# Spline weight reconstruction reworked: per-half-row cubics evaluated by short matmuls and merged under a byte mask

A Trainium2 kernel in Tile, reviewed for correctness before it was run.

## The reference

~~~python
import numpy as np
import jax
import jax.numpy as jnp
def _softmax(x, axis=-1):
    return jax.nn.softmax(x, axis=axis)
def _gelu(x):
    return jax.nn.gelu(x, approximate=True)
def _silu(x):
    return jax.nn.silu(x)
def _sigmoid(x):
    return jax.nn.sigmoid(x)
def _layernorm(x, axis=-1, eps=1e-05):
    m = jnp.mean(x, axis=axis, keepdims=True)
    v = jnp.var(x, axis=axis, keepdims=True)
    return (x - m) / jnp.sqrt(v + eps)
def _scatter_add(tgt, idx, src, axis=0):
    return tgt.at[idx].add(src)
def _segment_sum(src, seg, n):
    return jax.ops.segment_sum(src, seg, n)
kernel_name = 'mk_seq_preln_d1_jaxref_r8_788ef5'
def setup_inputs(seed: int=0):
    np.random.seed(seed)
    _w = jnp.asarray
    def _L0_attn_setup():
        import jax, jax.numpy as jnp
        import numpy as np
        DIM = 256
        N_HEADS = 16
        HEAD_DIM = DIM // N_HEADS
        WINDOW = 32
        B, S = (2, 256)
        key = jax.random.key(seed)
        kx, kq, kk, kv, ko = jax.random.split(key, 5)
        bound = 1.0 / np.sqrt(DIM)
        x = jax.random.normal(kx, (B, S, DIM), dtype=jnp.float32)
        wq = jax.random.uniform(kq, (DIM, DIM), jnp.float32, -bound, bound)
        wk = jax.random.uniform(kk, (DIM, DIM), jnp.float32, -bound, bound)
        wv = jax.random.uniform(kv, (DIM, DIM), jnp.float32, -bound, bound)
        wo = jax.random.uniform(ko, (DIM, DIM), jnp.float32, -bound, bound)
        return {'x': x, 'wq': wq, 'wk': wk, 'wv': wv, 'wo': wo}
    _L0_attn_in = _L0_attn_setup()
    def _L0_ffn_setup():
        import jax, jax.numpy as jnp
        import numpy as np
        HIDDEN = 256
        INTER = 1024
        COMPRESSION = 128.9
        def _n_ctrl(out_size, in_size):
            return max(16, int(out_size * in_size / COMPRESSION))
        def _catmull_rom_grid(n_ctrl, n_samples):
            t = np.linspace(0.0, n_ctrl - 1.0, n_samples, dtype=np.float64)
            i = np.clip(np.floor(t).astype(np.int64), 0, n_ctrl - 2)
            f = (t - i).astype(np.float32)
            idx = np.stack([np.clip(i + k, 0, n_ctrl - 1) for k in (-1, 0, 1, 2)], axis=0)
            return (jnp.asarray(idx.astype(np.int32)), jnp.asarray(f))
        def spline_reconstruct(control_points, out_size, in_size):
            n = out_size * in_size
            idx, f = _catmull_rom_grid(control_points.shape[0], n)
            p0, p1, p2, p3 = (control_points[idx[0]], control_points[idx[1]], control_points[idx[2]], control_points[idx[3]])
            f2 = f * f
            f3 = f2 * f
            w = 0.5 * (2.0 * p1 + (p2 - p0) * f + (2.0 * p0 - 5.0 * p1 + 4.0 * p2 - p3) * f2 + (3.0 * p1 - p0 - 3.0 * p2 + p3) * f3)
            return w.reshape(out_size, in_size)
        key = jax.random.key(seed)
        k0, k1, k2, k3 = jax.random.split(key, 4)
        hidden_states = jax.random.normal(k0, (4, 256, HIDDEN), dtype=jnp.float32)
        gate_cp = jax.random.normal(k1, (_n_ctrl(INTER, HIDDEN),), dtype=jnp.float32) * 0.02
        up_cp = jax.random.normal(k2, (_n_ctrl(INTER, HIDDEN),), dtype=jnp.float32) * 0.02
        down_cp = jax.random.normal(k3, (_n_ctrl(HIDDEN, INTER),), dtype=jnp.float32) * 0.02
        return {'hidden_states': hidden_states, 'gate_cp': gate_cp, 'up_cp': up_cp, 'down_cp': down_cp}
    _L0_ffn_in = _L0_ffn_setup()
    _d = {'L0_attn_x': _L0_attn_in['x'], 'L0_attn_wq': _L0_attn_in['wq'], 'L0_attn_wk': _L0_attn_in['wk'], 'L0_attn_wv': _L0_attn_in['wv'], 'L0_attn_wo': _L0_attn_in['wo'], 'L0_ffn_gate_cp': _L0_ffn_in['gate_cp'], 'L0_ffn_up_cp': _L0_ffn_in['up_cp'], 'L0_ffn_down_cp': _L0_ffn_in['down_cp']}
    _x0 = _d['L0_attn_x']
    _d['L0_attn_x'] = jax.random.normal(jax.random.fold_in(jax.random.key(seed), 1), (16, 256, 256), dtype=_x0.dtype)
    del _x0
    return _d
def reference(L0_attn_x, L0_attn_wq, L0_attn_wk, L0_attn_wv, L0_attn_wo, L0_ffn_gate_cp, L0_ffn_up_cp, L0_ffn_down_cp):
    def _L0_attn_ref(x, wq, wk, wv, wo):
        import jax, jax.numpy as jnp
        import numpy as np
        DIM = 256
        N_HEADS = 16
        HEAD_DIM = DIM // N_HEADS
        WINDOW = 32
        B, S = (2, 256)
        b, s, d = x.shape
        scale = HEAD_DIM ** (-0.5)
        q = (x @ wq.T).reshape(b, s, N_HEADS, HEAD_DIM)
        k = (x @ wk.T).reshape(b, s, N_HEADS, HEAD_DIM)
        v = (x @ wv.T).reshape(b, s, N_HEADS, HEAD_DIM)
        scores = jnp.einsum('bihd,bjhd->bhij', q, k) * scale
        idx = jnp.arange(s)
        mask = idx[None, :] - idx[:, None] > WINDOW // 2
        scores = jnp.where(mask[None, None, :, :], -jnp.inf, scores)
        attn = jax.nn.softmax(scores, axis=-1)
        out = jnp.einsum('bhij,bjhd->bihd', attn, v).reshape(b, s, d)
        return out @ wo.T
    def _L0_ffn_ref(hidden_states, gate_cp, up_cp, down_cp):
        import jax, jax.numpy as jnp
        import numpy as np
        HIDDEN = 256
        INTER = 1024
        COMPRESSION = 128.9
        def _n_ctrl(out_size, in_size):
            return max(16, int(out_size * in_size / COMPRESSION))
        def _catmull_rom_grid(n_ctrl, n_samples):
            t = np.linspace(0.0, n_ctrl - 1.0, n_samples, dtype=np.float64)
            i = np.clip(np.floor(t).astype(np.int64), 0, n_ctrl - 2)
            f = (t - i).astype(np.float32)
            idx = np.stack([np.clip(i + k, 0, n_ctrl - 1) for k in (-1, 0, 1, 2)], axis=0)
            return (jnp.asarray(idx.astype(np.int32)), jnp.asarray(f))
        def spline_reconstruct(control_points, out_size, in_size):
            n = out_size * in_size
            idx, f = _catmull_rom_grid(control_points.shape[0], n)
            p0, p1, p2, p3 = (control_points[idx[0]], control_points[idx[1]], control_points[idx[2]], control_points[idx[3]])
            f2 = f * f
            f3 = f2 * f
            w = 0.5 * (2.0 * p1 + (p2 - p0) * f + (2.0 * p0 - 5.0 * p1 + 4.0 * p2 - p3) * f2 + (3.0 * p1 - p0 - 3.0 * p2 + p3) * f3)
            return w.reshape(out_size, in_size)
        gate_w = spline_reconstruct(gate_cp, INTER, HIDDEN)
        up_w = spline_reconstruct(up_cp, INTER, HIDDEN)
        down_w = spline_reconstruct(down_cp, HIDDEN, INTER)
        gate = jnp.einsum('bsh,ih->bsi', hidden_states, gate_w)
        up = jnp.einsum('bsh,ih->bsi', hidden_states, up_w)
        inter = jax.nn.silu(gate) * up
        return jnp.einsum('bsi,hi->bsh', inter, down_w)
    x = L0_attn_x
    x = x + _L0_attn_ref(_layernorm(x, axis=-1), L0_attn_wq, L0_attn_wk, L0_attn_wv, L0_attn_wo)
    x = x + _L0_ffn_ref(_layernorm(x, axis=-1), L0_ffn_gate_cp, L0_ffn_up_cp, L0_ffn_down_cp)
    return x
_drawn_inputs = setup_inputs
def setup_inputs(seed=0):
    import zlib
    import numpy as np
    out = dict(_drawn_inputs(seed))
    spreads = {}
    factors = {'L0_attn_wq': 4.059, 'L0_attn_wk': 3.93, 'L0_ffn_up_cp': 3.12, 'L0_ffn_down_cp': 3.291}
    for name, (base, spread) in spreads.items():
        noise = np.random.default_rng([zlib.crc32(name.encode()), seed]).standard_normal(out[name].shape)
        drawn = base * np.exp(spread * noise) if base else spread * noise
        out[name] = jnp.asarray(drawn.astype(out[name].dtype))
    for name, factor in factors.items():
        out[name] = (out[name] * factor).astype(out[name].dtype)
    return out
~~~

## The kernel before

This version passed the check below.

~~~python
from contextlib import ExitStack
import numpy as np
import concourse.bass as bass
import concourse.tile as tile
from concourse import mybir
from concourse.masks import make_identity
from concourse._compat import with_exitstack
F32 = mybir.dt.float32
BF16 = mybir.dt.bfloat16
AF = mybir.ActivationFunctionType
ALU = mybir.AluOpType
AX = mybir.AxisListType
PSUM = bass.MemoryType.PSUM
P = 128
B, S, DIM = 16, 256, 256
H, HD = 16, 16
G = 4
LOOK = 16
INTER = 1024
EPS = 1e-5
NEG = -1e30
NROW = 1024
NTAP = 6
N_CTRL = 2033
JB = S + LOOK - P
HB = P // 2
I1 = P - LOOK
W1 = S - I1
M0 = P - LOOK
W0 = JB + HB + LOOK
def spline_basis():
    t = np.linspace(0.0, N_CTRL - 1.0, NROW * 256, dtype=np.float64)
    i = np.clip(np.floor(t).astype(np.int64), 0, N_CTRL - 2)
    f = (t - i).astype(np.float32).astype(np.float64).reshape(NROW, 256)
    r = np.arange(NROW)
    start = 2 * r - r // 64 - 1
    s = i.reshape(NROW, 256) - start[:, None]
    assert s.min() >= 0 and s.max() + 3 < NTAP
    f2, f3 = f * f, f * f * f
    four = (
        0.5 * (-f + 2.0 * f2 - f3),
        0.5 * (2.0 - 5.0 * f2 + 3.0 * f3),
        0.5 * (f + 4.0 * f2 - 3.0 * f3),
        0.5 * (-f2 + f3),
    )
    out = np.zeros((NROW, NTAP, 256), np.float32)
    rr, cc = np.meshgrid(r, np.arange(256), indexing="ij")
    for j, v in enumerate(four):
        out[rr, s + j, cc] = v
    assert not out[:, NTAP - 1, :P].any() and not out[:, 0, P:].any()
    return out
class InOrder:
    def __init__(self, tc, engine):
        self.tc, self.engine = tc, engine
    def __getattr__(self, name):
        fn = getattr(self.engine, name)
        def call(*args, **kwargs):
            return self.tc.keep_in_program_order(fn(*args, **kwargs))
        return call
@with_exitstack
def block_kernel(
    ctx: ExitStack,
    tc: tile.TileContext,
    x: bass.AP,
    wqT: bass.AP,
    wkT: bass.AP,
    wvT: bass.AP,
    woT: bass.AP,
    cps: bass.AP,
    basis: bass.AP,
    out: bass.AP,
):
    nc = tc.nc
    pe, dve, act, pool, sp = (
        InOrder(tc, e) for e in (nc.tensor, nc.vector, nc.scalar, nc.gpsimd, nc.sync)
    )
    const = ctx.enter_context(tc.tile_pool(name="const", bufs=1))
    sb = ctx.enter_context(tc.tile_pool(name="sb", bufs=2))
    sb1 = ctx.enter_context(tc.tile_pool(name="sb1", bufs=1))
    sb3 = ctx.enter_context(tc.tile_pool(name="sb3", bufs=3))
    sb4 = ctx.enter_context(tc.tile_pool(name="sb4", bufs=4))
    sb6 = ctx.enter_context(tc.tile_pool(name="sb6", bufs=6))
    sbx = ctx.enter_context(tc.tile_pool(name="sbx", bufs=10))
    dr = ctx.enter_context(tc.tile_pool(name="dr", bufs=2, space=bass.MemoryType.DRAM))
    ps_s = ctx.enter_context(tc.tile_pool(name="ps_s", bufs=1, space=PSUM))
    ps_f = ctx.enter_context(tc.tile_pool(name="ps_f", bufs=2, space=PSUM))
    ps_m = ctx.enter_context(tc.tile_pool(name="ps_m", bufs=2, space=PSUM))
    xs = {}
    def load_x(b, engine):
        xs[b] = sbx.tile([P, 2, DIM], F32, tag="x", name=f"x{b}")
        engine.dma_start(xs[b], x[b].rearrange("(c p) d -> p c d", p=P))
    bases = {}
    def load_basis(tt):
        bases[tt] = sb3.tile([P, NTAP, 256], F32, tag="basis", name=f"basis{tt}")
        act.dma_start(bases[tt], basis[tt * P : (tt + 1) * P])
    load_x(0, sp)
    w_in = {}
    for nm, src in (("q", wqT), ("k", wkT), ("v", wvT), ("o", woT)):
        t = const.tile([P, 2, DIM], F32, tag=f"w{nm}", name=f"w{nm}")
        act.dma_start(t, src.rearrange("(kc p) o -> p kc o", p=P))
        w_in[nm] = t
    cpw = const.tile([P, NROW // P, NTAP * 3], F32, tag="cpw", name="cpw")
    sp.dma_start(cpw, cps)
    load_x(1, sp)
    for tt in range(3):
        load_basis(tt)
    load_x(2, sp)
    ident = const.tile([P, P], F32, tag="ident", name="ident")
    make_identity(nc, ident)
    neghalf = const.tile([P, 2], F32, tag="neghalf", name="neghalf")
    pool.memset(neghalf, -0.5)
    mask0 = const.tile([P, JB], F32, tag="mask0", name="mask0")
    mask1 = const.tile([P, S], F32, tag="mask1", name="mask1")
    masks = (mask0, mask1)
    NQK = 3
    qks = [
        const.tile([P, 2, G, S], F32, tag=f"qk{i}", name=f"qk{i}") for i in range(NQK)
    ]
    vs = [
        const.tile([P, 2, H, 32], F32, tag=f"v{i}", name=f"v{i}") for i in range(NQK)
    ]
    ident2 = const.tile([P, 64], F32, tag="ident2", name="ident2")
    def scores_and_values(i):
        pool.memset(qks[i][:, 1], -1.0)
        pool.memset(vs[i], 0.0)
        pool.memset(vs[i][:, :, :, HD : HD + 1], 1.0)
    def constants():
        for t, n, first in ((mask0, JB, 0), (mask1, S, P)):
            pool.memset(t, 0.0)
            pool.affine_select(
                out=t, in_=t, compare_op=ALU.is_ge, fill=NEG, base=first + LOOK,
                pattern=[[-1, n]], channel_multiplier=1,
            )
    gateT = const.tile([P, 2, INTER], F32, tag="gateT", name="gateT")
    upT = const.tile([P, 2, INTER], F32, tag="upT", name="upT")
    downT = const.tile([P, 8, DIM], F32, tag="downT", name="downT")
    xns, xnTs, mxs, aus, aos, recs, x2s, x2Ts = ({} for _ in range(8))
    es, inters, pgs = {}, {}, {}
    moments = {}
    def norm_stats(b, nm):
        stats = sb.tile([P, 2, 6], F32, tag=f"stats{nm}", name=f"stats{nm}{b}")
        mv = sb.tile([P, 2, 2], F32, tag=f"mv{nm}", name=f"mv{nm}{b}")
        for c in range(2):
            dve.bn_stats(stats[:, c, :], xs[b][:, c, :])
            dve.bn_aggr(mv[:, c, :], stats[:, c, :])
        rstd = sb.tile([P, 2], F32, tag=f"rstd{nm}", name=f"rstd{nm}{b}")
        dve.tensor_scalar_add(rstd, mv[:, :, 1], EPS)
        pool.tensor_tensor(rstd, rstd, neghalf, ALU.pow)
        moments[b, nm] = mv, rstd
    def normed(b, nm):
        mv, rstd = moments.pop((b, nm))
        xn = sb.tile([P, 2, DIM], F32, tag=f"xn{nm}", name=f"xn{nm}{b}")
        for c in range(2):
            dve.tensor_scalar(
                xn[:, c, :], xs[b][:, c, :], mv[:, c, 0:1], rstd[:, c : c + 1],
                ALU.subtract, ALU.mult,
            )
        return xn
    def transposed(src, dst, nm):
        pt = ps_m.tile([P, 2, S], F32, tag="m", name=f"p{nm}")
        for kc in range(2):
            for c in range(2):
                pe.transpose(
                    pt[:, kc, c * P : (c + 1) * P],
                    src[:, c, kc * P : (kc + 1) * P],
                    ident,
                )
        act.copy(dst, pt)
    def stats_a(b):
        norm_stats(b, "a")
    def norm_a(b):
        xns[b] = normed(b, "a")
    def turn_a(b):
        xnTs[b] = sb.tile([P, 2, S], F32, tag="xnT", name=f"xnT{b}")
        transposed(xns.pop(b), xnTs[b], f"ta{b}")
    def project_qk(b):
        qkc = sb.tile([P, 2, 2, S], F32, tag="qkc", name=f"qkc{b}")
        for i, nm in enumerate("qk"):
            pq = ps_m.tile([P, 2, S], F32, tag="m", name=f"p{nm}{b}")
            for oc in range(2):
                for kc in range(2):
                    pe.matmul(
                        pq[:, oc, :],
                        lhsT=w_in[nm][:, kc, oc * P : (oc + 1) * P],
                        rhs=xnTs[b][:, kc, :],
                        start=(kc == 0),
                        stop=(kc == 1),
                    )
            act.activation(
                qkc[:, i], pq, AF.Copy, scale=HD**-0.5 if nm == "q" else 1.0
            )
        for gg in range(2):
            for r in range(4):
                at = 64 * gg + 16 * r
                sp.dma_start(
                    qks[b % NQK][32 * r : 32 * r + HD, :, gg::2, :], qkc[at : at + HD]
                )
    def project_v(b):
        pv = ps_m.tile([P, 2, DIM], F32, tag="m", name=f"pv{b}")
        for c in range(2):
            for kc in range(2):
                pe.matmul(
                    pv[:, c, :],
                    lhsT=xnTs[b][:, kc, c * P : (c + 1) * P],
                    rhs=w_in["v"][:, kc, :],
                    start=(kc == 0),
                    stop=(kc == 1),
                )
        for c in range(2):
            act.copy(
                vs[b % NQK][:, c, :, 0:HD],
                pv[:, c, :].rearrange("p (h d) -> p h d", d=HD),
            )
        del xnTs[b]
    tiles = [
        ps_s.tile([P, 2, 512], F32, tag=f"s{pr}", name=f"scores{pr}") for pr in range(2)
    ]
    def scores(qk, maxima, g, first, to, n):
        half = slice(first % P, first % P + HB)
        for r in range(4):
            q4 = slice(32 * r, 32 * r + HD + (0 if maxima else 1))
            on = 0 if maxima else 1
            pe.matmul(
                tiles[r // 2][half, r % 2, to : to + n],
                lhsT=qk[q4, on, g, first : first + HB],
                rhs=qk[q4, 1 - on, g, 0:n] if maxima else qk[q4, 0, g, S - n : S],
                start=True,
                stop=True,
            )
    def find_max(b, g, r, c, at, n):
        h = 4 * g + r
        seen = sb.tile([P, S], BF16, tag="seen", name=f"z{b}_{h}_{c}")
        dve.tensor_tensor_reduce(
            out=seen[:, 0:n],
            in0=tiles[r // 2][:, r % 2, at : at + n],
            in1=masks[c],
            scale=1.0,
            scalar=NEG,
            op0=ALU.add,
            op1=ALU.max,
            accum_out=mxs[b][:, c, h : h + 1],
        )
    def inner(nb, tb, g):
        has_n, has_t = 0 <= nb < B, 0 <= tb < B
        qn, qt = qks[nb % NQK], qks[tb % NQK]
        if has_n:
            if g == 0:
                mxs[nb] = sb.tile([P, 2, H], F32, tag="mx", name=f"mx{nb}")
            scores(qn, True, g, P, S, P + HB + LOOK)
        if has_t:
            scores(qt, False, g, HB, HB - LOOK, S - HB + LOOK)
        if has_n:
            scores(qn, True, g, P + HB, S, S)
        if has_t:
            scores(qt, False, g, 0, 0, S)
        if has_t:
            for pr in range(2):
                e = sb6.tile([P, 2, S], F32, tag="e0", name=f"e0{tb}_{g}_{pr}")
                act.activation(e, tiles[pr][:, :, 0:S], AF.Exp)
                pool.affine_select(
                    out=e[:, :, 0:M0], in_=e[:, :, 0:M0],
                    compare_op=ALU.is_ge, fill=0.0, base=LOOK,
                    pattern=[[0, 2], [1, M0]], channel_multiplier=-1,
                )
                es[tb, 0, g, pr] = e
        if has_n:
            for r in range(4):
                find_max(nb, g, r, 1, S, S)
    def outer(nb, tb, g2):
        has_n, has_t = 0 <= nb < B, 0 <= tb < B
        qn, qt = qks[nb % NQK], qks[tb % NQK]
        for gi in range(2):
            g, at = 2 * g2 + gi, W0 * gi
            if has_n:
                scores(qn, True, g, 0, at, HB + LOOK)
                scores(qn, True, g, HB, at, P + LOOK)
            if has_t:
                scores(qt, False, g, P, at + HB + LOOK, W1)
                scores(qt, False, g, P + HB, at + JB, W1 - HB)
        if has_t:
            for pr in range(2):
                e = sb4.tile([P, 2, 2, W1], F32, tag="e1", name=f"e1{tb}_{g2}_{pr}")
                act.activation(
                    e,
                    tiles[pr][:, :, 0 : 2 * W0].rearrange("p r (g c) -> p r g c", g=2)[
                        :, :, :, W0 - W1 : W0
                    ],
                    AF.Exp,
                )
                pool.affine_select(
                    out=e[:, :, :, 0:P], in_=e[:, :, :, 0:P],
                    compare_op=ALU.is_ge, fill=0.0, base=I1 + LOOK - P,
                    pattern=[[0, 2], [0, 2], [1, P]], channel_multiplier=-1,
                )
                es[tb, 1, g2, pr] = e
        if has_n:
            for r in range(4):
                for gi in range(2):
                    find_max(nb, 2 * g2 + gi, r, 0, W0 * gi, JB)
    def turn_max(b):
        mx = mxs.pop(b)
        pm = ps_m.tile([H, S], F32, tag="m", name=f"pm{b}")
        for c in range(2):
            pe.transpose(pm[:, c * P : (c + 1) * P], mx[:, c, :], ident)
        mxT = sb.tile([H, S], F32, tag="mxT", name=f"mxT{b}")
        act.copy(mxT, pm)
        for g in range(G):
            sp.dma_start(qks[b % NQK][HD:P:32, 0, g, :], mxT[4 * g : 4 * g + 4, :])
    def values(b, g2):
        if g2 == 0:
            aus[b] = sb.tile([P, G, S], F32, tag="au", name=f"au{b}")
        po = ps_m.tile([P, 2, S], F32, tag="m", name=f"po{b}_{g2}")
        for gg in range(2):
            g = 2 * g2 + gg
            for c, i, n in ((0, 0, S), (1, I1, W1)):
                for r in range(4):
                    pe.matmul(
                        po[32 * r : 32 * r + 32, gg, i : i + n],
                        lhsT=vs[b % NQK][:, c, 4 * g + r, :],
                        rhs=es[b, 1, g2, r // 2][:, r % 2, gg, :]
                        if c
                        else es[b, 0, g, r // 2][:, r % 2, :],
                        start=(c == 0),
                        stop=(c == 1),
                    )
        act.copy(aus[b][:, 2 * g2 : 2 * g2 + 2, :], po)
    def gather(b):
        au = aus.pop(b)
        den = sb.tile([4 * H, 64], F32, tag="den", name=f"den{b}")
        for g in range(G):
            sp.dma_start(
                den[16 * g : 16 * g + 16, :],
                au[HD:P:32, g, :].rearrange("r (q c) -> r q c", q=4),
            )
        recs[b] = den
        aos[b] = sb.tile([P, 2, S], F32, tag="ac", name=f"ac{b}")
        for gg in range(2):
            for r in range(4):
                at = 64 * gg + 16 * r
                sp.dma_start(aos[b][at : at + HD], au[32 * r : 32 * r + HD, gg::2, :])
    def invert(b):
        den = recs.pop(b)
        rec = sb.tile([4 * H, 64], F32, tag="rec", name=f"rec{b}")
        dve.reciprocal(rec, den)
        rd = dr.tile([H, S], F32, tag="rd", name=f"rd{b}")
        sp.dma_start(rd.rearrange("h (q c) -> (h q) c", q=4), rec)
        rb = sb.tile([P, 2, S], F32, tag="rb", name=f"rb{b}")
        for oc in range(2):
            sp.dma_start(
                rb[:, oc, :],
                rd[8 * oc : 8 * oc + 8, :].unsqueeze(1).to_broadcast([8, HD, S]),
            )
        recs[b] = rb
    def divide(b):
        dve.tensor_tensor(aos[b], aos[b], recs.pop(b), ALU.mult)
    def project_o(b):
        py = ps_m.tile([P, 2, DIM], F32, tag="m", name=f"py{b}")
        ao = aos.pop(b)
        for c in range(2):
            for kc in range(2):
                pe.matmul(
                    py[:, c, :],
                    lhsT=ao[:, kc, c * P : (c + 1) * P],
                    rhs=w_in["o"][:, kc, :],
                    start=(kc == 0),
                    stop=(kc == 1),
                )
        dve.tensor_tensor(xs[b], xs[b], py, ALU.add)
    def stats_f(b):
        norm_stats(b, "f")
    def norm_f(b):
        x2s[b] = normed(b, "f")
    def turn_f(b):
        x2Ts[b] = sb3.tile([P, 2, S], F32, tag="x2T", name=f"x2T{b}")
        transposed(x2s.pop(b), x2Ts[b], f"tf{b}")
    def gate_up(b, i):
        if i == 0:
            inters[b] = sb.tile([P, 8, S], F32, tag="inter", name=f"inter{b}")
        pp = []
        for nm, w in (("g", gateT), ("u", upT)):
            t = ps_f.tile([P, 2, S], F32, tag="f", name=f"p{nm}{b}_{i}")
            for ic in range(2):
                for kc in range(2):
                    at = (2 * i + ic) * P
                    pe.matmul(
                        t[:, ic, :],
                        lhsT=w[:, kc, at : at + P],
                        rhs=x2Ts[b][:, kc, :],
                        start=(kc == 0),
                        stop=(kc == 1),
                    )
            pp.append(t)
        th = sb.tile([P, 2, S], F32, tag="th", name=f"th{b}_{i}")
        act.activation(th, pp[0], AF.Tanh, scale=0.5)
        dve.scalar_tensor_tensor(th, th, 1.0, pp[0], ALU.add, ALU.mult)
        dve.tensor_tensor(inters[b][:, 2 * i : 2 * i + 2, :], th, pp[1], ALU.mult)
    def down(b, c):
        inter = inters[b]
        pd = ps_f.tile([P, DIM], F32, tag="f", name=f"pd{b}_{c}")
        for ic in range(8):
            pe.matmul(
                pd,
                lhsT=inter[:, ic, c * P : (c + 1) * P],
                rhs=downT[:, ic, :],
                start=(ic == 0),
                stop=(ic == 7),
            )
        dve.tensor_tensor(xs[b][:, c, :], xs[b][:, c, :], pd, ALU.add)
        if c == 1:
            sp.dma_start(out[b].rearrange("(c p) d -> p c d", p=P), xs.pop(b))
    diags = {}
    def diagonal(tt):
        diags[tt] = sb.tile([P, 3 * NTAP, 64], F32, tag="diag", name=f"diag{tt}")
        dve.tensor_tensor(
            diags[tt],
            ident2.unsqueeze(1).to_broadcast([P, 3 * NTAP, 64]),
            cpw[:, tt].unsqueeze(2).to_broadcast([P, 3 * NTAP, 64]),
            ALU.mult,
        )
    def spline(tt, kc):
        bt, diag = bases[tt], diags[tt]
        pw = [
            ps_f.tile([P, 2 * S], F32, tag="f", name=f"pw{tt}_{kc}_{half}")
            for half in range(2)
        ]
        for k in range(kc, kc + NTAP - 1):
            for half in range(2):
                rows = slice(64 * half, 64 * half + 64)
                pe.matmul(
                    pw[half][:, 0:192],
                    lhsT=bt[rows, k, kc * P : (kc + 1) * P],
                    rhs=diag[rows, 3 * k : 3 * k + 3, :],
                    start=(k == kc),
                    stop=(k == kc + NTAP - 2),
                )
        for half in range(2):
            at = tt * P + 64 * half
            act.copy(gateT[:, kc, at : at + 64], pw[half][:, 0:64])
            act.copy(upT[:, kc, at : at + 64], pw[half][:, 64:128])
            act.activation(
                downT[:, kc::2, at // 4 : at // 4 + 16],
                pw[half][:, 128:192].rearrange("p (o q) -> p q o", q=4),
                AF.Copy,
                scale=0.5,
            )
        if kc == 1:
            if tt + 3 < NROW // P:
                load_basis(tt + 3)
            if tt + 2 < NROW // P:
                diagonal(tt + 2)
    def do(stage, b, *args):
        if 0 <= b < B:
            stage(b, *args)
    splines = {
        (1, 1): 1, (1, 3): 2, (1, 5): 1, (1, 6): 1, (1, 7): 2,
        (2, 1): 1, (2, 3): 2, (2, 5): 1, (2, 6): 1, (2, 7): 1,
        (3, 3): 1, (3, 5): 1, (3, 7): 1,
    }
    halves = iter([(tt, kc) for tt in range(NROW // P) for kc in range(2)])
    def fill(s, gap):
        for _ in range(splines.get((s, gap), 0)):
            spline(*next(halves))
        if gap == 1:
            do(gate_up, s - 5, 3)
        first = 2 if s >= B else 3
        second = 3 if s >= B else 5 if s == 4 else 4
        if gap == first:
            do(gate_up, s - 4, 0)
        if gap == second:
            do(gate_up, s - 4, 1)
    for t in tiles:
        dve.memset(t, 0.0)
    run = ps_f.tile([P, 2 * S], F32, tag="f", name="run")
    for _ in range(12):
        pe.matmul(run[:, 0:P], lhsT=ident, rhs=ident, start=True, stop=True)
    scores_and_values(0)
    constants()
    stats_a(0)
    norm_a(0)
    turn_a(0)
    for s in range(B + 6):
        pb, nb, tb, ob, db = s, s - 1, s - 2, s - 3, s - 5
        if 3 <= s + 2 < B:
            load_x(s + 2, sp)
        inner(nb, tb, 0)
        do(values, ob, 1)
        do(gather, ob)
        do(turn_f, ob - 1)
        do(stats_a, pb + 1)
        if s == 0:
            for i in range(1, NQK):
                scores_and_values(i)
        fill(s, 1)
        do(norm_a, pb + 1)
        if s == 0:
            dve.tensor_tensor(ident2, ident[:, 0:64], ident[:, 64:128], ALU.add)
            diagonal(0)
            diagonal(1)
        inner(nb, tb, 1)
        do(invert, ob)
        do(project_qk, pb)
        fill(s, 2)
        outer(nb, tb, 0)
        fill(s, 3)
        inner(nb, tb, 2)
        do(values, tb, 0)
        do(turn_a, pb + 1)
        fill(s, 4)
        do(divide, ob)
        inner(nb, tb, 3)
        fill(s, 5)
        do(down, db, 0)
        outer(nb, tb, 1)
        do(project_o, ob)
        do(gate_up, s - 4, 2)
        do(stats_f, ob)
        do(norm_f, ob)
        fill(s, 6)
        do(turn_max, nb)
        fill(s, 7)
        do(project_v, pb)
        do(down, db, 1)
def kernel(**inputs):
    import concourse.bacc as bacc
    from concourse.bass_utils import run_bass_kernel_spmd
    def cp(name):
        a = np.asarray(inputs[name])
        return np.concatenate([a[:1], a[:1], a, a[-1:], a[-1:]])
    arrays = {"x": np.ascontiguousarray(inputs["L0_attn_x"])}
    for nm in ("wq", "wk", "wv", "wo"):
        arrays[nm + "T"] = np.ascontiguousarray(np.asarray(inputs["L0_attn_" + nm]).T)
    r = np.arange(NROW)
    at = (2 * r - r // 64)[:, None] + np.arange(NTAP)
    taps = np.stack([cp(f"L0_ffn_{nm}_cp")[at] for nm in ("gate", "up", "down")], axis=2)
    arrays["cps"] = np.ascontiguousarray(
        taps.reshape(NROW // P, P, NTAP * 3).transpose(1, 0, 2)
    )
    arrays["basis"] = spline_basis()
    nc = bacc.Bacc("TRN2", target_bir_lowering=False, num_devices=1)
    args = [
        nc.dram_tensor(n, a.shape, mybir.dt.from_np(a.dtype), kind="ExternalInput").ap()
        for n, a in arrays.items()
    ]
    out = nc.dram_tensor("out", (B, S, DIM), F32, kind="ExternalOutput").ap()
    with tile.TileContext(nc) as tc:
        block_kernel(tc, *args, out)
    r = run_bass_kernel_spmd(nc, [arrays], core_ids=[0])
    return r.results[0]["out"]
~~~

## The change

The kernel used to stream a large six-tap basis table and multiply it by diagonal matrices of control points to rebuild the three FFN weight matrices. The new version uses the fact that 128 consecutive samples cross at most one knot. Each half row is therefore one of two cubics in a centred coordinate, and each cubic is a contraction of 16 terms (4 taps × 4 powers) on the tensor engine. The scalar engine copies the first cubic, and a predicated vector copy overlays the second wherever a host-made uint8 mask is set. This removes the basis traffic and most of the matmul work from the start of the pipeline.

~~~diff
--- before.py
+++ after.py
@@ -1,5 +1,6 @@
 from contextlib import ExitStack
+from math import comb
 import numpy as np
 import concourse.bass as bass
 import concourse.tile as tile
 from concourse import mybir
@@ -19,37 +20,40 @@
 INTER = 1024
 EPS = 1e-5
 NEG = -1e30
 NROW = 1024
-NTAP = 6
 N_CTRL = 2033
+NTAB = NROW + P
 JB = S + LOOK - P
 HB = P // 2
 I1 = P - LOOK
 W1 = S - I1
 M0 = P - LOOK
 W0 = JB + HB + LOOK
-def spline_basis():
+def spline_tables():
     t = np.linspace(0.0, N_CTRL - 1.0, NROW * 256, dtype=np.float64)
-    i = np.clip(np.floor(t).astype(np.int64), 0, N_CTRL - 2)
-    f = (t - i).astype(np.float32).astype(np.float64).reshape(NROW, 256)
-    r = np.arange(NROW)
-    start = 2 * r - r // 64 - 1
-    s = i.reshape(NROW, 256) - start[:, None]
-    assert s.min() >= 0 and s.max() + 3 < NTAP
-    f2, f3 = f * f, f * f * f
-    four = (
-        0.5 * (-f + 2.0 * f2 - f3),
-        0.5 * (2.0 - 5.0 * f2 + 3.0 * f3),
-        0.5 * (f + 4.0 * f2 - 3.0 * f3),
-        0.5 * (-f2 + f3),
+    i = np.clip(np.floor(t).astype(np.int64), 0, N_CTRL - 2).reshape(NROW, 2, P)
+    first = i[:, :, 0]
+    second = i - first[:, :, None]
+    assert second.min() == 0 and second.max() == 1
+    step = (N_CTRL - 1.0) / (NROW * 256 - 1)
+    mid = (256 * np.arange(NROW)[:, None] + P * np.arange(2) + 0.5 * (P - 1)) * step
+    place, h = (np.arange(P) - 0.5 * (P - 1)) / HB, HB * step
+    cubic = 0.5 * np.array(
+        [[0, -1, 2, -1], [2, 0, -5, 3], [0, 1, 4, -3], [0, 0, -1, 1]], np.float64
     )
-    out = np.zeros((NROW, NTAP, 256), np.float32)
-    rr, cc = np.meshgrid(r, np.arange(256), indexing="ij")
-    for j, v in enumerate(four):
-        out[rr, s + j, cc] = v
-    assert not out[:, NTAP - 1, :P].any() and not out[:, 0, P:].any()
-    return out
+    tab = np.zeros((2, 2, 32, NTAB))
+    for kc in range(2):
+        for piece in range(2):
+            f = mid[:, kc] - first[:, kc] - piece
+            for k in range(4):
+                for p in range(4):
+                    for n in range(p, 4):
+                        tab[kc, piece, 4 * k + p, 0:NROW] += (
+                            cubic[k, n] * comb(n, p) * f ** (n - p) * h**p
+                        )
+                    tab[kc, piece, 4 * k + p, NROW:] = place**p
+    return first, second.transpose(2, 1, 0).astype(np.uint8), tab.reshape(P, NTAB).astype(np.float32)
 class InOrder:
     def __init__(self, tc, engine):
         self.tc, self.engine = tc, engine
     def __getattr__(self, name):
@@ -66,9 +70,10 @@
     wkT: bass.AP,
     wvT: bass.AP,
     woT: bass.AP,
     cps: bass.AP,
-    basis: bass.AP,
+    tab: bass.AP,
+    second: bass.AP,
     out: bass.AP,
 ):
     nc = tc.nc
     pe, dve, act, pool, sp = (
@@ -88,23 +93,23 @@
     xs = {}
     def load_x(b, engine):
         xs[b] = sbx.tile([P, 2, DIM], F32, tag="x", name=f"x{b}")
         engine.dma_start(xs[b], x[b].rearrange("(c p) d -> p c d", p=P))
-    bases = {}
-    def load_basis(tt):
-        bases[tt] = sb3.tile([P, NTAP, 256], F32, tag="basis", name=f"basis{tt}")
-        act.dma_start(bases[tt], basis[tt * P : (tt + 1) * P])
     load_x(0, sp)
     w_in = {}
     for nm, src in (("q", wqT), ("k", wkT), ("v", wvT), ("o", woT)):
         t = const.tile([P, 2, DIM], F32, tag=f"w{nm}", name=f"w{nm}")
         act.dma_start(t, src.rearrange("(kc p) o -> p kc o", p=P))
         w_in[nm] = t
-    cpw = const.tile([P, NROW // P, NTAP * 3], F32, tag="cpw", name="cpw")
-    sp.dma_start(cpw, cps)
     load_x(1, sp)
-    for tt in range(3):
-        load_basis(tt)
+    tab_in = const.tile([P, NTAB], F32, tag="tab", name="tab_in")
+    sp.dma_start(tab_in, tab)
+    cp_in = const.tile([P, 3, NROW], F32, tag="cp", name="cp_in")
+    second_in = const.tile([P, 2, NROW], mybir.dt.uint8, tag="second", name="second_in")
+    for w in range(3):
+        sp.dma_start(cp_in[:, w, :], cps[w])
+        if w == 0:
+            sp.dma_start(second_in, second)
     load_x(2, sp)
     ident = const.tile([P, P], F32, tag="ident", name="ident")
     make_identity(nc, ident)
     neghalf = const.tile([P, 2], F32, tag="neghalf", name="neghalf")
@@ -118,9 +123,8 @@
     ]
     vs = [
         const.tile([P, 2, H, 32], F32, tag=f"v{i}", name=f"v{i}") for i in range(NQK)
     ]
-    ident2 = const.tile([P, 64], F32, tag="ident2", name="ident2")
     def scores_and_values(i):
         pool.memset(qks[i][:, 1], -1.0)
         pool.memset(vs[i], 0.0)
         pool.memset(vs[i][:, :, :, HD : HD + 1], 1.0)
@@ -407,60 +411,52 @@
             )
         dve.tensor_tensor(xs[b][:, c, :], xs[b][:, c, :], pd, ALU.add)
         if c == 1:
             sp.dma_start(out[b].rearrange("(c p) d -> p c d", p=P), xs.pop(b))
-    diags = {}
-    def diagonal(tt):
-        diags[tt] = sb.tile([P, 3 * NTAP, 64], F32, tag="diag", name=f"diag{tt}")
-        dve.tensor_tensor(
-            diags[tt],
-            ident2.unsqueeze(1).to_broadcast([P, 3 * NTAP, 64]),
-            cpw[:, tt].unsqueeze(2).to_broadcast([P, 3 * NTAP, 64]),
-            ALU.mult,
+    def coefficients(w):
+        dve.scalar_tensor_tensor(
+            cp_in[:, w, :], cp_in[:, w, :], 0.5 if w == 2 else 1.0, tab_in[:, 0:NROW],
+            ALU.mult, ALU.mult,
         )
-    def spline(tt, kc):
-        bt, diag = bases[tt], diags[tt]
+    def spline(w, kc, part):
+        n = NROW // 2
+        at = slice(n * part, n * part + n)
         pw = [
-            ps_f.tile([P, 2 * S], F32, tag="f", name=f"pw{tt}_{kc}_{half}")
-            for half in range(2)
+            ps_f.tile([P, n], F32, tag="f", name=f"pw{w}_{kc}_{part}_{piece}")
+            for piece in range(2)
         ]
-        for k in range(kc, kc + NTAP - 1):
-            for half in range(2):
-                rows = slice(64 * half, 64 * half + 64)
-                pe.matmul(
-                    pw[half][:, 0:192],
-                    lhsT=bt[rows, k, kc * P : (kc + 1) * P],
-                    rhs=diag[rows, 3 * k : 3 * k + 3, :],
-                    start=(k == kc),
-                    stop=(k == kc + NTAP - 2),
-                )
-        for half in range(2):
-            at = tt * P + 64 * half
-            act.copy(gateT[:, kc, at : at + 64], pw[half][:, 0:64])
-            act.copy(upT[:, kc, at : at + 64], pw[half][:, 64:128])
-            act.activation(
-                downT[:, kc::2, at // 4 : at // 4 + 16],
-                pw[half][:, 128:192].rearrange("p (o q) -> p q o", q=4),
-                AF.Copy,
-                scale=0.5,
-            )
-        if kc == 1:
-            if tt + 3 < NROW // P:
-                load_basis(tt + 3)
-            if tt + 2 < NROW // P:
-                diagonal(tt + 2)
+        for piece in range(2):
+            rows = slice(64 * kc + 32 * piece, 64 * kc + 32 * piece + 16)
+            pe.matmul(
+                pw[piece], lhsT=tab_in[rows, NROW:], rhs=cp_in[rows, w, at],
+                start=True, stop=True,
+            )
+        if w < 2:
+            to = (gateT, upT)[w][:, kc, at]
+            where, pw = second_in[:, kc, at], pw
+        else:
+            to = downT[:, kc::2, n // 4 * part : n // 4 * (part + 1)]
+            where, pw[0], pw[1] = (
+                t.rearrange("p (o q) -> p q o", q=4)
+                for t in (second_in[:, kc, at], pw[0], pw[1])
+            )
+        act.copy(to, pw[0])
+        dve.copy_predicated(to, where, pw[1])
     def do(stage, b, *args):
         if 0 <= b < B:
             stage(b, *args)
     splines = {
-        (1, 1): 1, (1, 3): 2, (1, 5): 1, (1, 6): 1, (1, 7): 2,
-        (2, 1): 1, (2, 3): 2, (2, 5): 1, (2, 6): 1, (2, 7): 1,
-        (3, 3): 1, (3, 5): 1, (3, 7): 1,
+        (1, 1): 1, (1, 3): 2, (1, 4): 1, (1, 5): 1, (1, 6): 1, (1, 7): 1,
+        (2, 1): 1, (2, 3): 1, (2, 5): 1, (2, 7): 1,
+        (3, 3): 1,
     }
-    halves = iter([(tt, kc) for tt in range(NROW // P) for kc in range(2)])
+    pieces = iter(
+        [(w, kc, part) for part in range(2) for w in range(2) for kc in range(2)]
+        + [(2, kc, part) for part in range(2) for kc in range(2)]
+    )
     def fill(s, gap):
         for _ in range(splines.get((s, gap), 0)):
-            spline(*next(halves))
+            spline(*next(pieces))
         if gap == 1:
             do(gate_up, s - 5, 3)
         first = 2 if s >= B else 3
         second = 3 if s >= B else 5 if s == 4 else 4
@@ -484,19 +480,20 @@
             load_x(s + 2, sp)
         inner(nb, tb, 0)
         do(values, ob, 1)
         do(gather, ob)
+        if s == 1:
+            coefficients(2)
         do(turn_f, ob - 1)
         do(stats_a, pb + 1)
         if s == 0:
             for i in range(1, NQK):
                 scores_and_values(i)
         fill(s, 1)
         do(norm_a, pb + 1)
         if s == 0:
-            dve.tensor_tensor(ident2, ident[:, 0:64], ident[:, 64:128], ALU.add)
-            diagonal(0)
-            diagonal(1)
+            coefficients(0)
+            coefficients(1)
         inner(nb, tb, 1)
         do(invert, ob)
         do(project_qk, pb)
         fill(s, 2)
@@ -522,21 +519,18 @@
         do(down, db, 1)
 def kernel(**inputs):
     import concourse.bacc as bacc
     from concourse.bass_utils import run_bass_kernel_spmd
-    def cp(name):
-        a = np.asarray(inputs[name])
-        return np.concatenate([a[:1], a[:1], a, a[-1:], a[-1:]])
     arrays = {"x": np.ascontiguousarray(inputs["L0_attn_x"])}
     for nm in ("wq", "wk", "wv", "wo"):
         arrays[nm + "T"] = np.ascontiguousarray(np.asarray(inputs["L0_attn_" + nm]).T)
-    r = np.arange(NROW)
-    at = (2 * r - r // 64)[:, None] + np.arange(NTAP)
-    taps = np.stack([cp(f"L0_ffn_{nm}_cp")[at] for nm in ("gate", "up", "down")], axis=2)
-    arrays["cps"] = np.ascontiguousarray(
-        taps.reshape(NROW // P, P, NTAP * 3).transpose(1, 0, 2)
-    )
-    arrays["basis"] = spline_basis()
+    first, second, tab = spline_tables()
+    at = np.clip(first.T[:, None, None, :] + np.arange(2)[:, None, None] + np.arange(-1, 3)[:, None], 0, N_CTRL - 1)
+    cps = np.zeros((3, 2, 2, 8, 4, NROW), np.float32)
+    for w, nm in enumerate(("gate", "up", "down")):
+        cps[w, :, :, 0:4] = np.asarray(inputs[f"L0_ffn_{nm}_cp"])[at][:, :, :, None]
+    arrays["cps"] = cps.reshape(3, P, NROW)
+    arrays["tab"], arrays["second"] = tab, np.ascontiguousarray(second)
     nc = bacc.Bacc("TRN2", target_bir_lowering=False, num_devices=1)
     args = [
         nc.dram_tensor(n, a.shape, mybir.dt.from_np(a.dtype), kind="ExternalInput").ap()
         for n, a in arrays.items()
~~~

## The check

The check is the build for the chip, then a run in the instruction-level simulator with its race detector on. The run must end, and the outputs must be finite and agree with the reference within bounds. The ways it can end:

A. it passes
B. a data race: two accesses to the same memory (SBUF, PSUM or DRAM) that nothing orders, a PSUM bank conflict among them
C. a semaphore race: a wait that different increments can meet, or an increment or clear that is not ordered with a wait and can change what the wait sees
D. deadlock or hang: instructions wait on each other for ever, whether the build finds the cycle, the simulator stops, or the run times out
E. NaN or inf turns up in an output or on the way
F. wrong values: finite, but they differ from the reference by more than the check allows
G. a read of memory that was never written or still holds another tile's data, or an access out of bounds
H. the build refuses the kernel: no space, an operand or instruction that the hardware rules do not allow, or a check of the builder such as low-precision accumulation
I. the chip stops the program with an error

## The review, before the run

**Host tables.** The step is 2032/262143 ≈ 0.00775, so 127 steps span 0.984. The floor moves at most once per half row, and the assertion on `second` holds. At the clipped end, row 1023 with kc=1 starts at t ≈ 2031.016. There `first` is 2031, `second` stays 0 and f reaches 1, as in the reference.

The `cubic` rows match the reference's coefficients of p0 to p3. The expansion `comb(n, p) * f ** (n - p) * h**p` against `place**p` is the binomial expansion of (f + place·h)^n. The centre offset stays within about [-0.51, 1.49], so fp32 cancellation is mild. Values outside a cubic's own interval are finite and are masked away.

**Layouts.** `tab` flattens to partition 64·kc + 32·piece + 4k + p. `cps` has shape (3,2,2,8,4,NROW) with only `0:4` filled, and flattens to the same partition numbers. `at` broadcasts to (kc, piece, tap, row) and clips like the reference. Dictionary order (cps, tab, second) equals parameter order.

For down, flat row r = 4h + q and ic = 2q + kc. `downT[:, kc::2, ...]` with `"p (o q) -> p q o"` gives exactly that, with 128 values of h per part. The 0.5 for the tanh form of silu moved into `coefficients(2)`.

The three-way unpack from a generator is safe. Its tuple is built from the original `pw` before any assignment.

**Matmul legality.** Operands start at partition 0, 32, 64 or 96 with K=16, and both operands use the same rows. The attention scores already use these starts. N=512 fp32 is exactly one 2 KiB bank. Each matmul is its own group with start and stop. The two row tiles write two different banks.

**PSUM slots.** `ps_f` has two slots, and each call makes two tiles. `pw[0]` is released by the scalar copy and `pw[1]` by the predicated copy. The next call's matmuls wait for those releases. Both readers depend only on earlier PE work, so program order is a valid schedule. The total stays 4 + 2 + 2 = 8 banks. No gate/up tile competes, since `gate_up` starts at s=4 and the last spline is at s=3.

**Counts.** The schedule sums to 7 + 4 + 1 = 12. The iterator yields 8 gate/up pieces and 4 down pieces, also 12, so there is no StopIteration and no missing piece. Down pieces begin at (2,3), after `coefficients(2)` at s=1. `gate_up` first reads at s=4 and `down` at s=5.

**Ordering.** `act.copy(to, pw[0])` and `dve.copy_predicated(to, where, pw[1])` write the same region. Tile sees the overlapping writes and orders them. Elements where the mask is 0 were already written by the copy, so nothing unwritten remains. ACT and DVE read different banks. `coefficients` works elementwise in place, the same idiom as `th`. Nothing rewrites `cp_in` afterwards.

**Uninitialised reads.** `tab_in`, `cp_in` and `second_in` are loaded in full. The pad rows 16–31 of each block are zeros and no matmul reads them.

**SBUF.** About 18.6 KB per partition is added. About 28 KB of basis, diagonal and tap tiles goes away.

**Vector rules.** The predicated copy has one PSUM input. All operands start at partition 0, which satisfies the equal-start check that the Trainium skill's page "VectorE: DVE Perf Modes" lists for CopyPredicated. The patterns have at most two free dimensions.

**Least trusted place.** It is `dve.copy_predicated(to, where, pw[1])`. The instruction is new to this kernel. Its argument order and its acceptance of a uint8 mask beside fp32 PSUM data cannot be settled from this file. Destination, mask, data is the natural order, and an integer mask is the natural type. A refusal at build is the main residual risk, and swapped operands giving wrong values come second.

Chances: A 0.87, B 0.01, C 0.005, D 0.015, E 0.005, F 0.035, G 0.01, H 0.045, I 0.005.

Forecast: A.

## The result

The version passed the check. It also gave the right result on a Trainium2 chip.

## Why

Nothing was run with a part left out, so for this version only the passing check and the right result on the chip are measured. The reasons below are read from the code.

**One knot per half row.** The step is 2032/262143 ≈ 0.00775, so the 127 steps inside a half row span about 0.984. The floor can rise at most once, and `assert second.min() == 0 and second.max() == 1` enforces it when the tables are built. Two cubics per half row are therefore enough. A half row of 256 samples would span about 1.98, and the assertion would stop it.

**Partition layout.** `tab` and `cps` both flatten to partition 64·kc + 32·piece + 4k + p, so `cp_in[:, w, :]` times `tab_in[:, 0:NROW]` pairs each control point with its own power coefficient. The matmul contracts 16 rows against `place**p` in `tab_in[rows, NROW:]`. The factor 0.5 for down, once an activation scale, is now in `coefficients(2)`. Losing it in the move would have doubled the FFN term.

**The merge.** `act.copy(to, pw[0])` writes the whole region, then `dve.copy_predicated(to, where, pw[1])` overwrites where the mask is 1. The two writes overlap, so the framework orders them as emitted. Emitted the other way round, the copy would have erased every second-piece value, giving finite but wrong weights. The runs settle that the builder takes a uint8 mask beside fp32 PSUM data, and that the argument order is right.

**PSUM.** Each `[P, n]` tile is 512 fp32 values, one bank. Pieces 0 and 1 start 32 partitions apart, so they are different row tiles, and each writes its own bank. The Trainium skill's "PSUM — Partial Sum Buffer" says two row tiles writing one bank and quadrant at once collide. Packing both pieces into one bank would have courted that (not run).

**Slots.** `ps_f` holds two tiles and each call takes both. The next call's first matmul needs the release of `pw[0]`, read by the ACT copy, and its second needs that of `pw[1]`, read by the predicated copy. The predicated copy waits for the matmul of piece 1 and for the ACT copy, and the ACT copy waits for the matmul of piece 0. Every wait points to something earlier in code order, so no cycle forms.

**Schedule.** `splines` asks for 7 pieces at s=1, 4 at s=2 and 1 at s=3, and the iterator yields 8 + 4 = 12. The eighth, last gate/up piece falls at (2, 1). The first down piece falls at (2, 3), after `coefficients(2)` at s=1. `gate_up` first reads at s=4 and `down` at s=5. A count too many would have raised StopIteration. A count too few would have left columns of `downT` unwritten.

**Down layout.** Flat row r is 4h + q and ic is 2q + kc. Mask and both PSUM tiles go through the same `"p (o q) -> p q o"`, which matches `downT[:, kc::2, ...]`. Splitting the mask as `(q o)` instead would have kept its shape and applied it to the wrong elements.

The evidence does not settle how close the outputs come to the check's bounds, or whether the two row-tiled matmuls really overlap in time on the chip.

## On a chip

The check counts a PSUM bank conflict as a data race and ended with none; nothing shown here says whether its detector also covers two row-tiled matmuls of one engine. The Trainium skill's "PSUM — Partial Sum Buffer" describes such collisions as hardware errors. Here the chip run gave the right result, and the code gives each piece its own bank.

## The review in hindsight

The forecast was right. What decided it was counting rather than trust: 7 + 4 + 1 = 12 pieces against 8 + 4 yielded, the partition number 64·kc + 32·piece + 4k + p derived for both tables, and the order of the two writers of `to`. It put its least trust in `dve.copy_predicated(to, where, pw[1])`, the one instruction new to the kernel, and said the file could not settle it; the runs did.

Two statements were loose. "Both readers depend only on earlier PE work" is not exact, since the predicated copy also waits for the ACT copy into the same region, as the review itself says under ordering. The slot argument survives because that copy is earlier in code order too. The added SBUF, put at "About 18.6 KB", is 4608 + 12288 + 2048 = 18944 bytes per partition, a slip with no effect.

## What to carry to other kernels

When a table-driven step is replaced by a shorter formula with a select, check that an assertion bounds the number of cases, and derive the flattened partition index of every host table that meets on chip. When one engine fills a region and another overlays part of it, check that the full write is emitted first, that the overlay waits for it, and that mask, data and destination name the same elements in the same order. Count the scheduled pieces against the iterator, and place the first reader after the last piece.
